# A change to a kernel

A Trainium2 kernel in Tile. Each change is traced through the code before it is run; then its result is given, and at the end why.

## The inputs

The reference program's inputs, by name, type and shape:

~~~text
x: float32 [32, 128, 128]
ctx_1024: float32 [32, 77, 128]
mask_Bx1xSxS2_ff1: float32 [32, 1, 128, 77]
L0_attn_Wq: float32 [128, 128]
L0_attn_Wk: float32 [128, 128]
L0_attn_Wv: float32 [128, 128]
L0_attn_Wo: float32 [128, 128]
L0_attn_gn_weight: float32 [128]
L0_attn_gn_bias: float32 [128]
L0_xattn_wq_w: float32 [128, 128]
L0_xattn_wq_b: float32 [128]
L0_xattn_wk_w: float32 [128, 128]
L0_xattn_wk_b: float32 [128]
L0_xattn_wv_w: float32 [128, 128]
L0_xattn_wv_b: float32 [128]
L0_xattn_wo_w: float32 [128, 128]
L0_xattn_wo_b: float32 [128]
L0_ffn_ln1_g: float32 [128]
L0_ffn_ln1_b: float32 [128]
L0_ffn_attn_w: float32 [128, 128]
L0_ffn_ln2_g: float32 [128]
L0_ffn_ln2_b: float32 [128]
L0_ffn_gate_w: float32 [8, 128]
L0_ffn_gate_proj: float32 [8, 512, 128]
L0_ffn_up_proj: float32 [8, 512, 128]
L0_ffn_down_proj: float32 [8, 128, 512]
L1_attn_W_write: float32 [128, 128]
L1_attn_W_read: float32 [128, 128]
L1_attn_decay: float32 []
L1_attn_log_alpha: float32 []
L1_xattn_Wq: float32 [128, 128]
L1_xattn_Wk: float32 [128, 128]
L1_xattn_Wv: float32 [128, 128]
L1_xattn_Wp: float32 [128, 128]
L1_xattn_bp: float32 [128]
L1_xattn_lq1: float32 [4]
L1_xattn_lk1: float32 [4]
L1_xattn_lq2: float32 [4]
L1_xattn_lk2: float32 [4]
L1_xattn_subln_w: float32 [8]
L1_ffn_Wg: float32 [8, 128]
L1_ffn_W1: float32 [8, 256, 128]
L1_ffn_W2: float32 [8, 128, 256]
L1_ffn_W3: float32 [8, 256, 128]
~~~

## The kernel

This version passes the check below. Parts that the changes do not touch are left out, as marked.

~~~python
import math
from contextlib import ExitStack
import numpy as np
import concourse.bass as bass
import concourse.tile as tile
from concourse import mybir
from concourse._compat import with_exitstack
F32 = mybir.dt.float32
I32 = mybir.dt.int32
U32 = mybir.dt.uint32
AF = mybir.ActivationFunctionType
ALU = mybir.AluOpType
AX = mybir.AxisListType
P = 128
B, S, D = 32, 128, 128
S2 = 78
G = 4
NG = B // G
NE = 8
CAP = B * S // NE
I0, I1 = 512, 256
STEPS = 16
DX = D + NE
KT = 26
HALF = 16
NT = 2 * HALF + NE - 1
WROW = 2 * I0 + (I0 // P) * D
# ... lines 28 to 30 left out
WMATS = [
    "L0_attn_Wq", "L0_attn_Wk", "L0_attn_Wv", "L0_attn_Wo",
    "L0_xattn_wq_w", "L0_xattn_wk_w", "L0_xattn_wo_w", "L0_ffn_attn_w",
    "L1_attn_W_write", "L1_attn_W_read",
    "L1_xattn_Wq", "L1_xattn_Wk", "L1_xattn_Wp",
# ... lines 36 to 42 left out
def shape_constants():
# ... lines 44 to 47 left out
    cols["before"] = (p[:, None] < p[None, :]) * 1.0
    cols["blk16"] = (p[:, None] // 16 == p[None, :] // 16) / 16.0
    cols["lag"] = np.maximum(p[None, :] - 1 - p[:, None], 0)
    cols["parity"] = np.broadcast_to(
# ... lines 52 to 63 left out
    cols["iota8"] = np.broadcast_to(np.arange(NE)[None, :], (P, NE))
    cols["iota32"] = np.broadcast_to(np.arange(32)[None, :], (P, 32))
    cols["before16"] = (p[:, None] // 16 == p[None, :] // 16) & (p[:, None] < p[None, :])
    cols["lower16"] = (p[:, None] // 16 < p[None, :] // 16) / 16.0
    cols["tile_no"] = np.broadcast_to(np.arange(NT)[None, :], (P, NT))
    cols["quad"] = p[:, None] // 32 == np.arange(4)[None, :]
    cols["token"] = p[:, None] + P * (2 * np.arange(16)[None, None, :] + np.arange(2)[None, :, None]).reshape(1, B)
    cols["eps"] = np.full((P, 1), EPS)
    at, parts, n = {}, [], 0
    for name, v in cols.items():
        v = np.asarray(v, np.float32)
        at[name] = (n, n + v.shape[1])
        parts.append(v)
# ... lines 77 to 82 left out
def search_steps():
# ... lines 84 to 87 left out
    return np.ascontiguousarray(np.broadcast_to(steps.reshape(1, -1), (P, 3 * STEPS)).astype(np.int32))
@with_exitstack
def kernel_body(ctx: ExitStack, tc: tile.TileContext, a: dict, at: dict):
    nc = tc.nc
    cp = ctx.enter_context(tc.tile_pool(name="const", bufs=1))
    st = ctx.enter_context(tc.tile_pool(name="stream", bufs=2))
    wk = ctx.enter_context(tc.tile_pool(name="work", bufs=2))
    sm = ctx.enter_context(tc.tile_pool(name="small", bufs=4))
# ... lines 96 to 102 left out
    def bank3(name):
        return bank(name).rearrange("p (b f) -> p b f", b=G)
    cst = cp.tile(list(a["consts"].shape), F32, name="cst")
    nc.sync.dma_start(cst, a["consts"])
    wm = cp.tile([P, len(WMATS), P], F32, name="wm")
    nc.sync.dma_start(wm, a["wmats"])
    vec = cp.tile([P, len(VECS)], F32, name="vec")
# ... lines 110 to 112 left out
    def w_(name):
        return wm[:, WMATS.index(name), :]
# ... lines 115 to 118 left out
    dmat = cp.tile([P, 8, P], F32, name="dmat")
    wv = cp.tile([P, 2, P], F32, name="wv")
    rows = cp.tile([P, 2, P], F32, name="rows")
    lam_in = cp.tile([P, 4, 4], F32, name="lam_in")
    router = cp.tile([P, 2, NE], F32, name="router")
# ... lines 124 to 144 stand in the diff
    nc.sync.dma_start(lam_in, a["lams"])
    nc.sync.dma_start(router, a["router"])
    halves = range(B // HALF)
    table = a["experts0"].rearrange("e p w -> (e p) w")
# ... lines 149 to 155 stand in the diff
        done = []
        for j in range(0, NT, G):
            n = min(G, NT - j)
            done.append(nc.sync.dma_start(xslot[i][j * P : (j + n) * P, :].rearrange("(j p) d -> p j d", p=P), zero[:, :n, :]))
        cleared.append(done)
    pick = [cp.tile([P, 2, NE, HALF], F32, name=f"pick{i}") for i in halves]
    share = [cp.tile([P, HALF, 2], F32, name=f"share{i}") for i in halves]
    place = [cp.tile([P, 2, HALF], I32, name=f"place{i}") for i in halves]
    which = [cp.tile([P, NT], I32, name=f"which{i}") for i in halves]
    score = cp.tile([P, 2, NE, B // 2], F32, name="score")
    xrow = dr.tile([B * S, DX], F32, name="xrow")
    total = dr.tile([B * S, D], F32, name="total")
    slots = dr.tile([NE * CAP], I32, name="slots")
    steps = cp.tile([P, STEPS, 3], I32, name="steps")
    nc.sync.dma_start(steps, a["steps"].rearrange("p (n k) -> p n k", k=3))
    gam = cp.tile([P, 1], F32, name="gam")
    nc.scalar.activation(gam, v_("decay"), AF.Sigmoid)
    lgam = cp.tile([P, 1], F32, name="lgam")
    nc.scalar.activation(lgam, gam, AF.Ln)
    mem = cp.tile([P, P], F32, name="mem")
    nc.scalar.activation(mem, c_("lag"), AF.Exp, scale=lgam)
    nc.vector.tensor_mul(mem, mem, c_("before"))
    alpha = cp.tile([P, 1], F32, name="alpha")
    nc.scalar.activation(alpha, v_("log_alpha"), AF.Exp)
    lprod = cp.tile([P, 2, 4], F32, name="lprod")
    lpair = lam_in.rearrange("p (m t) j -> p m t j", t=2)
    nc.vector.tensor_mul(lprod, lpair[:, :, 0, :], lpair[:, :, 1, :])
    lsum = cp.tile([P, 2], F32, name="lsum")
    nc.vector.tensor_reduce(lsum, lprod, AX.X, ALU.add)
    lexp = cp.tile([P, 2], F32, name="lexp")
    nc.scalar.activation(lexp, lsum, AF.Exp)
    lam = cp.tile([P, 1], F32, name="lam")
    nc.vector.tensor_scalar(lam, lexp[:, 0:1], lexp[:, 1:2], LAMBDA_INIT, ALU.subtract, ALU.add)
    subw = cp.tile([P, 1], F32, name="subw")
    nc.vector.tensor_scalar(subw, v_("subln"), 1.0 - LAMBDA_INIT, None, ALU.mult)
    nlam = cp.tile([P, 1], F32, name="nlam")
    nc.vector.tensor_scalar(nlam, lam, -1.0, None, ALU.mult)
    wp1 = cp.tile([P, P], F32, name="wp1")
    nc.vector.tensor_scalar(wp1, w_("L1_xattn_Wp"), subw, None, ALU.mult)
    pbias = bank("pbias")[:, :P]
    nc.tensor.matmul(pbias, lhsT=v_("L0_xattn_wv_b").broadcast_to([P, P]), rhs=w_("L0_xattn_wo_w"), start=True, stop=True)
    nc.vector.tensor_add(rows[:, 0, :], rows[:, 0, :], pbias)
    def rsqrt(var, n, name):
        r = sm.tile([P, n], F32, tag=f"rs{n}", name=name)
        nc.scalar.activation(r, var, AF.Sqrt, bias=c_("eps"))
        nc.vector.reciprocal(r, r)
        return r
    def layernorm(out, x, name, apply="vector"):
        bs = sm.tile([P, G, 6], F32, tag="bst", name=f"bs_{name}")
        mv = sm.tile([P, G, 2], F32, tag="bmv", name=f"mv_{name}")
        for b in range(G):
            nc.vector.bn_stats(bs[:, b, :], x[:, b, :])
            nc.vector.bn_aggr(mv[:, b, :], bs[:, b, :])
        r = rsqrt(mv[:, :, 1], G, f"r_{name}")
        if apply == "scalar":
            nb = sm.tile([P, G], F32, tag="lnb", name=f"nb_{name}")
            nc.vector.scalar_tensor_tensor(nb, mv[:, :, 0], -1.0, r, ALU.mult, ALU.mult)
            for b in range(G):
                nc.scalar.activation(out[:, b, :], x[:, b, :], AF.Identity, bias=nb[:, b : b + 1], scale=r[:, b : b + 1])
# ... lines 215 to 219 left out
    def transposed(x, name, scale=None, bias=None, out=None, width=D):
        pt = bank3(f"pt_{name}")
        for b in range(G):
            nc.tensor.transpose(pt[:, b, :], x[:, b, :width], ident)
        if out is None:
            out = wk.tile([P, G, S], F32, tag="xT", bufs=3, name=f"xT_{name}")
        if scale is None and bias is None:
            nc.scalar.copy(out, pt)
        else:
            nc.scalar.activation(
                out, pt, AF.Identity, bias=0.0 if bias is None else bias, scale=1.0 if scale is None else scale
            )
        return out
    def per_tile(xT, weight, name):
        po = bank3(f"po_{name}")
        for b in range(G):
            nc.tensor.matmul(po[:, b, :], lhsT=xT[:, b, :], rhs=weight, start=True, stop=True)
        return po
    def new_x(name, tag="xn", bufs=3):
        return st.tile([P, G, D], F32, tag=tag, bufs=bufs, name=name)
# ... lines 240 to 265 stand in the diff
                qT[:, b0 : b0 + 2, :].unsqueeze(2).broadcast_to([P, 2, 2, S]),
                c_("qmask").unsqueeze(1).unsqueeze(3).broadcast_to([P, 2, 2, S]),
                ALU.mult,
            )
            pscs = [pair("rsc") for _ in range(2)]
            for i in range(2):
                for p in range(4):
                    pr = slice(32 * p, 32 * p + 32)
                    nc.tensor.matmul(
                        pscs[p // 2][:, p % 2, i * 256 : i * 256 + 256],
                        lhsT=kT[pr, b0 + i, :],
                        rhs=qm[pr, i, :, :],
# ... lines 278 to 281 left out
            for k in range(2):
                rt = wk.tile([P, 2, 2, 2 * S], F32, tag="pT", bufs=3, name="rt")
                nc.vector.tensor_mul(
                    rt,
                    pscs[k].rearrange("p k (b f) -> p k b f", b=2),
                    dmat[:, 4 * k : 4 * k + 4, :]
                    .rearrange("p (k h) s -> p k (h s)", k=2)
                    .unsqueeze(2)
# ... lines 290 to 311 stand in the diff
            pm[:, : 2 * G], lhsT=c_("blk16"), rhs=mv.rearrange("p b t -> p (b t)"), start=True, stop=True
        )
        gm = sm.tile([P, G, 2], F32, tag="gm", name="gm")
        nc.vector.tensor_copy(gm, pm[:, : 2 * G].rearrange("p (b t) -> p b t", t=2))
        dv = sm.tile([P, G], F32, tag="dv", name="dv")
# ... lines 317 to 321 left out
        nc.vector.tensor_add(var, pd2[:, :G], gm[:, :, 1])
        r = rsqrt(var, G, "gn_r")
        sc = sm.tile([P, G], F32, tag="gsc", name="gsc")
        nc.vector.tensor_scalar(sc, r, v_("L0_attn_gn_weight"), None, ALU.mult)
# ... lines 326 to 338 stand in the diff
        pv = bank("pvc")[:, : 3 * P].rearrange("p (t d) -> p t d", t=3)
        for t in range(3):
            nc.tensor.matmul(
                pv[: 4 * KT, t, :],
                lhsT=c4[:, b].rearrange("p h k -> p (h k)")[:, t::3],
                rhs=wv[:, layer, :],
# ... lines 345 to 351 stand in the diff
    def attend(chunk, vb, num, den):
        for out, lhs in ((num, vb), (den, vmask)):
            for t in range(3):
                for j in range(4):
                    js = slice(32 * j, 32 * j + 32)
                    nc.tensor.matmul(
                        out[js, :],
                        lhsT=lhs[: 4 * KT, t, js],
                        rhs=chunk(j, t),
                        start=(t == 0),
# ... lines 362 to 369 stand in the diff
        qT = wk.tile([P, G, S], F32, tag="qT", name="cqT")
        nc.scalar.activation(
# ... lines 372 to 380 stand in the diff
            nc.gpsimd.tensor_tensor(
                km,
                kT[:, b, :].unsqueeze(1).broadcast_to([P, 4, S2]),
                c_("kmask0").unsqueeze(2).broadcast_to([P, 4, S2]),
                ALU.mult,
            )
            ph = wk.tile([P, 16, S2], F32, tag="prob", bufs=3, name="prob0")
            pscs = [pair("csc") for _ in range(2)]
            for r in range(4):
                rr = slice(32 * r, 32 * r + 32)
                nc.tensor.matmul(
                    pscs[r // 2][:, r % 2, : 4 * S2], lhsT=qT[rr, b, :], rhs=km[rr, :, :], start=True, stop=True
                )
            for k in range(2):
                nc.vector.tensor_mul(
                    ph[:, 8 * k : 8 * k + 8, :].rearrange("p (r h) k -> p r h k", r=2),
                    pscs[k][:, :, : 4 * S2].rearrange("p r (h k) -> p r h k", h=4),
                    mk[:, b, :].unsqueeze(1).unsqueeze(1).broadcast_to([P, 2, 4, S2]),
                )
            z = wk.tile([P, 16, S2], F32, tag="prob", bufs=3, name="z")
            nc.vector.tensor_scalar(z, ph, 0.0, NEG_INF, ALU.is_equal, ALU.mult)
            nc.gpsimd.tensor_tensor(ph, ph, z, ALU.add)
            mx = sm.tile([P, 16], F32, tag="mx", name="mx0")
            nc.vector.tensor_reduce(mx, ph, AX.X, ALU.max)
            nc.gpsimd.tensor_tensor(ph, ph, mx.unsqueeze(2).broadcast_to([P, 16, S2]), ALU.subtract)
            return ph
        def reads(b, ph):
# ... lines 408 to 421 left out
            acc = bank3("pav0")
            attend(lambda j, t: pT[: 4 * KT, j // 2, j % 2, t, :], vbs[b], acc[:, 0, :], acc[:, 1, :])
            rd = wk.tile([P, S], F32, tag="rd", name="rd0")
            nc.vector.reciprocal(rd, acc[:, 1, :])
            nc.vector.tensor_mul(oT[:, b, :], acc[:, 0, :], rd)
        pr = weights(0)
        for b in range(G):
            yield
# ... lines 430 to 436 stand in the diff
        nc.vector.tensor_add(xb, po, xb)
        x2 = new_x(f"x2_{g}", tag="x2", bufs=2)
        layernorm(x2, xb, "l0x")
        return x2
    sent = [[] for _ in halves]
    z2s = {}
    def route(g, x2):
# ... lines 444 to 449 stand in the diff
        nc.vector.tensor_add(h, po, x2)
# ... lines 451 to 456 stand in the diff
        pl = bank("pl")[:, : G * NE].rearrange("p (b e) -> p b e", e=NE)
        for b in range(G):
            nc.tensor.matmul(pl[:, b, :], lhsT=tT[:, b, :], rhs=router[:, 0, :], start=True, stop=True)
        lg = sm.tile([P, G, NE], F32, tag="lg", name="lg")
        nc.vector.tensor_copy(lg, pl)
        tv = sm.tile([P, G, NE], F32, tag="tv", name="tv")
        ti = sm.tile([P, G, NE], U32, tag="ti", name="ti")
        for b in range(G):
            nc.vector.max(tv[:, b, :], lg[:, b, :])
            nc.vector.max_index(ti[:, b, :], tv[:, b, :], lg[:, b, :])
        tf = sm.tile([P, G, 2], F32, tag="tf", name="tf")
        nc.vector.tensor_copy(tf, ti[:, :, 0:2])
        ew = share[half][:, at0 : at0 + G, :]
        nc.vector.tensor_sub(ew, tv[:, :, 0:2], tv[:, :, 0:1].broadcast_to([P, G, 2]))
        nc.scalar.activation(ew, ew, AF.Exp)
        dn = sm.tile([P, G], F32, tag="dn", name="dn")
        nc.vector.tensor_add(dn, ew[:, :, 0], ew[:, :, 1])
        nc.vector.reciprocal(dn, dn)
        nc.vector.tensor_mul(ew, ew, dn.unsqueeze(2).broadcast_to([P, G, 2]))
        for k in range(2):
            nc.vector.tensor_tensor(
                pick[half][:, k, :, at0 : at0 + G],
                c_("iota8").unsqueeze(2).broadcast_to([P, NE, G]),
                tf[:, :, k].unsqueeze(1).broadcast_to([P, NE, G]),
                ALU.is_equal,
            )
    def dispatch(half):
        sel = wk.tile([P, NE, HALF], F32, tag="sel", bufs=1, name="sel")
        nc.vector.tensor_add(sel, pick[half][:, 0], pick[half][:, 1])
# ... lines 486 to 488 left out
        nc.vector.tensor_tensor_scan(rank, ones, pt, 0.0, ALU.mult, ALU.add)
# ... lines 490 to 493 left out
        full = sm.tile([P, 1], I32, tag="full", bufs=1, name="full")
        nc.vector.tensor_scalar(full, po[:, 1:2], 16.0, 127.0, ALU.mult, ALU.add)
# ... lines 496 to 502 left out
        nc.vector.tensor_scalar(off, first_tile, float(P), po[:, 0:1], ALU.mult, ALU.add)
        nc.vector.tensor_scalar(rank, rank, off, -1.0, ALU.add, ALU.add)
# ... lines 505 to 507 left out
        for k in range(2):
            nc.vector.tensor_mul(sel, pick[half][:, k], spot)
            with nc.allow_low_precision(reason="one term is a whole number and the others are zero"):
                nc.vector.tensor_reduce(place[half][:, k, :], sel.rearrange("p e b -> p b e"), AX.X, ALU.add)
# ... lines 512 to 517 left out
        nc.vector.tensor_scalar(which[half], pw, float(P * (NE - 1)), c_("token")[:, 0:1], ALU.min, ALU.add)
        for b in range(HALF):
            for k in range(2):
                put = nc.gpsimd.indirect_dma_start(
                    out=xslot[half],
                    out_offset=bass.IndirectOffsetOnAxis(ap=place[half][:, k, b : b + 1].bitcast(U32), axis=0),
                    in_=z2s[(half * HALF + b) // G][:, b % G, :],
                    in_offset=None,
                )
                after(put, cleared[half])
                for other in sent[half]:
                    tc.declare_no_dep(put.ins, other.ins, reason="no two choices share a slot")
                sent[half].append(put)
            if b % 4 == 3:
                yield
    def sorted_experts(half):
        yield from dispatch(half)
        done = []
        for j0 in range(0, NT, G):
            n = min(G, NT - j0)
            xs = wk.tile([P, G, D], F32, tag="ye", bufs=3, name="xs0")
            get = nc.sync.dma_start(xs[:, :n, :], xslot[half][j0 * P : (j0 + n) * P, :].rearrange("(j p) d -> p j d", p=P))
            after(get, sent[half])
            pt = bank3("pt_xs")
            for j in range(n):
                nc.tensor.transpose(pt[:, j, :], xs[:, j, :], ident)
            xT = wk.tile([P, G, S], F32, tag="tT", bufs=2, name="tT0")
# ... lines 545 to 552 stand in the diff
                    out_offset=None,
                    in_=table,
                    in_offset=bass.IndirectOffsetOnAxis(ap=which[half][:, j0 + j : j0 + j + 1].bitcast(U32), axis=0),
                )
                pg, pu = bank("pg"), bank("pu")
                for i, po in enumerate((pg, pu)):
# ... lines 559 to 561 left out
                            po[:, cs], lhsT=w[:, i * I0 + c * P : i * I0 + (c + 1) * P], rhs=xT[:, j, :], start=True, stop=True
                        )
                sg = wk.tile([P, I0], F32, tag="t2", bufs=4, name="sg")
                nc.scalar.activation(sg, pg, AF.Silu)
# ... lines 566 to 585 stand in the diff
            for k in range(2):
                nc.gpsimd.indirect_dma_start(
                    out=both[:, k, :],
                    out_offset=None,
                    in_=yslot[half],
                    in_offset=bass.IndirectOffsetOnAxis(ap=place[half][:, k, at0 + b : at0 + b + 1].bitcast(U32), axis=0),
                )
            for k in range(2):
# ... lines 594 to 600 stand in the diff
        xT = wk.tile([P, G, S + 1], F32, tag="xTm", bufs=1, name="xTm")
        nc.gpsimd.memset(xT[:, :, 0:1], 0.0)
        transposed(x3, "mem", out=xT[:, :, 1:])
        pv = per_tile(xT[:, :, 1:], w_("L1_attn_W_write"), "mv")
        v = wk.tile([P, G, D], F32, tag="t2", bufs=4, name="mval")
        nc.scalar.copy(v, pv)
        pm = bank3("pm")
        for b in range(G):
# ... lines 609 to 614 stand in the diff
        rT = wk.tile([P, G, S], F32, tag="xT", bufs=3, name="rT")
        nc.scalar.copy(rT, pr)
        po = per_tile(rT, w_("L1_attn_W_read"), "mr")
# ... lines 618 to 634 stand in the diff
        kms = [wk.tile([P, 2, 8, S2], F32, tag="prob", bufs=3, name="km1") for _ in range(2)]
        km = [kms[b // 2][:, b % 2] for b in range(G)]
        for b in range(G):
            nc.gpsimd.tensor_tensor(
                km[b],
                kT[:, b, :].unsqueeze(1).broadcast_to([P, 8, S2]),
                c_("kmask1").unsqueeze(2).broadcast_to([P, 8, S2]),
                ALU.mult,
            )
        vbs = [values(c4, b, 1) for b in range(G)]
        mx = wk.tile([P, 4, G, 2, 4], F32, tag="mx1", name="mx1")
        for b in range(G):
            for k in range(2):
                pscs = [pair("dsc") for _ in range(2)]
                for w in range(4):
                    rr = slice(32 * w, 32 * w + 32)
                    nc.tensor.matmul(
                        pscs[w // 2][:, w % 2, : 4 * S2],
                        lhsT=qT[rr, b, :],
# ... lines 654 to 657 left out
                for m in range(2):
                    nc.vector.tensor_reduce(
                        mx[:, 2 * m : 2 * m + 2, b, k, :],
                        pscs[m][:, :, : 4 * S2].rearrange("p r (h k) -> p r h k", h=4),
# ... lines 662 to 664 left out
            yield
# ... lines 666 to 669 left out
        def weights(b):
            pTs = [wk.tile([P, 2, 2, 3, S], F32, tag="pT", bufs=3, name="pT1") for _ in range(2)]
            for k in range(2):
                pts = [pair("dst") for _ in range(2)]
                fold = c_("fold")[:, (2 * b + k) * 4 * KT : (2 * b + k + 1) * 4 * KT]
                for t in range(3):
                    for w in range(4):
                        rr = slice(32 * w, 32 * w + 32)
                        nc.tensor.matmul(
                            pts[w // 2][: 4 * KT, w % 2, t * S : (t + 1) * S],
                            lhsT=km[b][rr, 4 * k : 4 * k + 4, :].rearrange("p h k -> p (h k)")[:, t::3],
                            rhs=qT[rr, b, :],
# ... lines 682 to 701 left out
        def reads(b, pTs):
            acc = bank("pav1").rearrange("p (m n s) -> p m n s", m=2, n=2)
            for m in range(2):
                attend(
                    lambda j, t: pTs[m][: 4 * KT, j % 2, j // 2, t, :], vbs[b], acc[:, m, 0, :], acc[:, m, 1, :]
                )
            rd = wk.tile([P, 2, S], F32, tag="rd2", name="rd1")
            nc.vector.reciprocal(rd, acc[:, :, 1, :])
            nc.vector.tensor_mul(rd, acc[:, :, 0, :], rd)
            nc.vector.scalar_tensor_tensor(oT[:, b, :], rd[:, 1, :], nlam, rd[:, 0, :], ALU.mult, ALU.add)
# ... lines 712 to 717 stand in the diff
        nc.tensor.matmul(ps2, lhsT=c_("blk8"), rhs=sq.rearrange("p b s -> p (b s)"), start=True, stop=True)
        rms = wk.tile([P, G * S], F32, tag="t2", bufs=4, name="rms")
# ... lines 720 to 732 stand in the diff
            nc.tensor.matmul(pl[:, b, :], lhsT=x5T[:, b, :], rhs=router[:, 1, :], start=True, stop=True)
        nc.vector.tensor_copy(both[:, :, D:], pl)
        nc.vector.tensor_copy(
            score[:, :, :, g * G // 2 : (g + 1) * G // 2].rearrange("p j e i -> p i j e"),
# ... lines 737 to 739 left out
        nc.sync.dma_start(xrow[rows_g, :].rearrange("(b s) d -> s b d", s=S), both)
        nc.sync.dma_start(total[rows_g, :].rearrange("(b s) d -> s b d", s=S), x5)
    tk = None
    def small(shape, dtype, name, bufs=1):
        return tk.tile(shape, dtype, tag=name, bufs=bufs, name=name)
# ... lines 745 to 748 left out
    def choose():
        pt = bank3("pt_score")
        for j in range(2):
            nc.tensor.transpose(pt[:, j, :], score[:, j, :, :].rearrange("p e i -> p (e i)"), ident)
        sT = wk.tile([P, 2 * P], F32, tag="qT", name="sT")
        nc.vector.tensor_copy(sT, pt[:, 0:2, :].rearrange("p j s -> p (j s)"))
        enough = CAP / 16 - 1 / 32
        def count(out, op, scalar, total):
            nc.vector.tensor_scalar(out, sT, scalar, None, op, ALU.add, accum_out=total)
        hit = wk.tile([P, 2 * P], F32, tag="t2", bufs=4, name="hit")
        c0 = small([P, 1], F32, "c0")
        count(hit, ALU.is_ge, 0.0, c0)
        tot = summed(c_("blk16"), c0, 1, "sign")
        key = small([P, 1], I32, "key")
        nc.vector.tensor_scalar(key, tot, enough, -1.0, ALU.is_lt, ALU.mult)
        cand = small([P, 3], I32, "cand", 2)
        nc.vector.tensor_tensor(cand, steps[:, 0, :], key.broadcast_to([P, 3]), ALU.bitwise_xor)
        for n in range(STEPS):
            sh, k = max(29 - 2 * n, 0), 3 if n < STEPS - 1 else 1
            cnt = small([P, 3], F32, "cnt", 2)
# ... lines 769 to 771 left out
            gain = small([P, 3], F32, "gain", 2)
            nc.vector.tensor_scalar(gain[:, :k], tot, enough, float(1 << sh), ALU.is_ge, ALU.mult)
            up = small([P, 1], I32, "up", 2)
            with nc.allow_low_precision(reason="sums of a few powers of two"):
                nc.vector.tensor_reduce(up, gain[:, :k], AX.X, ALU.add)
            if n < STEPS - 1:
                cand = small([P, 3], I32, "cand", 2)
                nc.vector.scalar_tensor_tensor(
                    cand, steps[:, n + 1, :], up, key.broadcast_to([P, 3]), ALU.bitwise_xor, ALU.bitwise_xor
# ... lines 781 to 783 left out
        above = wk.tile([P, 2 * P], F32, tag="qT", name="above")
        same = wk.tile([P, 2 * P], F32, tag="qm", bufs=1, name="same")
        cc = small([P, 2], F32, "cc")
        count(above, ALU.is_gt, least, cc[:, 0:1])
        count(same, ALU.is_equal, least, cc[:, 1:2])
        need = small([P, 1], F32, "need")
        nc.vector.tensor_scalar(need, summed(c_("blk16"), cc[:, 0:1], 1, "above"), -16.0, float(CAP), ALU.mult, ALU.add)
        off = small([P, 2], F32, "off")
        nc.vector.tensor_copy(off, summed(c_("before16"), cc, 2, "off"))
        ra = wk.tile([P, 2 * P], F32, tag="t2", bufs=4, name="ra")
        rs = wk.tile([P, 2 * P], F32, tag="t2", bufs=4, name="rs")
        one = wk.tile([P, 2 * P], F32, tag="t2", bufs=4, name="one")
# ... lines 796 to 802 stand in the diff
        nc.vector.tensor_scalar(rs, rs, off[:, 1:2], need, ALU.add, ALU.min)
        nc.vector.scalar_tensor_tensor(ra, ra, off[:, 0:1], rs, ALU.add, ALU.add)
        nc.vector.tensor_mul(ra, ra, keep)
        pp = bank3("pt_place")
# ... lines 807 to 809 left out
    def strength(taken):
        flat = score.rearrange("p j e i -> p e j i")
        part = small([P, NE], F32, "part", 2)
# ... lines 813 to 815 left out
        t8 = small([NE, 1], F32, "t8")
        nc.vector.tensor_reduce(t8, pT[:NE, :P], AX.X, ALU.max)
        dg = small([NE, NE], F32, "dg")
        nc.vector.tensor_scalar(dg, ident[:NE, :NE], t8, -1.0, ALU.mult, ALU.mult)
        pb = bank("pb2")[:, :NE]
# ... lines 821 to 827 stand in the diff
        nc.scalar.activation(w, w, AF.Exp)
        nc.gpsimd.tensor_tensor(w, w, taken, ALU.mult)
        part = small([P, NE], F32, "part", 2)
        nc.vector.tensor_reduce(part, w.rearrange("p j e i -> p e j i"), AX.XY, ALU.add)
        inv = small([P, NE], F32, "inv")
        nc.vector.reciprocal(inv, summed(ones, part, NE, "sum"))
# ... lines 834 to 846 stand in the diff
        for q in range(2):
            es = slice(4 * q, 4 * q + 4)
            po = bank("pslot")[:, :64]
            for j in range(2):
                ol = wk.tile([P, H, 4, 16], F32, tag="pT", bufs=3, name="ol")
                nc.vector.tensor_tensor(
                    ol.rearrange("p i e x -> p e i x"),
                    lo[:, j, es, :].unsqueeze(3).broadcast_to([P, 4, H, 16]),
                    c_("iota32")[:, :16].unsqueeze(1).unsqueeze(1).broadcast_to([P, 4, H, 16]),
# ... lines 856 to 858 left out
                nc.gpsimd.tensor_tensor(flat, flat, token[:, j, :].unsqueeze(2).broadcast_to([P, H, 64]), ALU.mult)
                for k in range(2):
                    ks = slice(k * H // 2, (k + 1) * H // 2)
                    oh = wk.tile([P, H // 2, 4, 32], F32, tag="prob", bufs=3, name="oh")
                    nc.vector.tensor_tensor(
                        oh.rearrange("p i e x -> p e i x"),
                        hi[:, j, es, ks].unsqueeze(3).broadcast_to([P, 4, H // 2, 32]),
                        c_("iota32").unsqueeze(1).unsqueeze(1).broadcast_to([P, 4, H // 2, 32]),
                        ALU.is_equal,
                    )
                    for i in range(H // 2):
                        nc.tensor.matmul(
                            po,
                            lhsT=oh[:, i].rearrange("p e x -> p (e x)"),
                            rhs=ol[:, k * H // 2 + i].rearrange("p e x -> p (e x)"),
                            start=(j == 0 and k == 0 and i == 0),
                            stop=(j == 1 and k == 1 and i == H // 2 - 1),
                        )
            own = small([P, 4, 16], F32, "own", 2)
            nc.vector.tensor_tensor(
                own, po.rearrange("p (e x) -> p e x", e=4), c_("quad").unsqueeze(2).broadcast_to([P, 4, 16]), ALU.mult
            )
            ids = small([P, 16], I32, "ids", 2)
            with nc.allow_low_precision(reason="one term is a whole number and the others are zero"):
                nc.vector.tensor_reduce(ids, own.rearrange("p e x -> p x e"), AX.X, ALU.add)
            part = slots[4 * q * CAP : 4 * (q + 1) * CAP]
            nc.sync.dma_start(part.rearrange("(p x) -> p x", x=16), ids)
            ix = small([P, 4, 4], I32, "ix", 2)
            nc.sync.dma_start(ix, part.rearrange("(e p t) -> p e t", e=4, t=4))
            index.append(ix)
        return index, taken
    def moe1(index, taken):
        nh = I1 // P
        wts = []
        for e in range(0, NE, 2):
            w = wk.tile([P, 2, 2 * I1 + nh * D], F32, tag="wt", bufs=3, name="wt1")
# ... lines 895 to 897 left out
        for e in range(0, NE, 2):
            xs = wk.tile([P, 2, 4, DX], F32, tag="pT", bufs=3, name="xs")
# ... lines 900 to 910 left out
        ntop, inv = strength(taken)
        before = []
        for e in range(NE):
            xs = rows_of[e]
            tT = wk.tile([P, G, S], F32, tag="xT", bufs=3, name="tT1")
            transposed(xs, "x5b", out=tT, width=D)
            gate = small([P, 4], F32, "gate", 2)
            nc.scalar.activation(gate, xs[:, :, D + e], AF.Exp, bias=ntop[:, e : e + 1])
            nc.vector.tensor_scalar(gate, gate, inv[:, e : e + 1], None, ALU.mult)
            hts = []
            for c in range(I1 // P):
# ... lines 922 to 928 left out
                hts.append(sg)
            pd = bank3("pd1")
            for t in range(4):
                for c in range(I1 // P):
                    nc.tensor.matmul(
                        pd[:, t, :], lhsT=hts[c][:, t * S : (t + 1) * S], rhs=wts[e][:, 2 * I1 + c * D : 2 * I1 + (c + 1) * D],
                        start=(c == 0), stop=(c == I1 // P - 1),
                    )
            ye = wk.tile([P, G, D], F32, tag="ye", bufs=3, name="ye")
            nc.vector.tensor_tensor(ye, pd, gate.unsqueeze(2).broadcast_to([P, 4, D]), ALU.mult)
            now = []
            for t in range(4):
                add = nc.gpsimd.indirect_dma_start(
                    out=total,
                    out_offset=bass.IndirectOffsetOnAxis(ap=index[e // 4][:, e % 4, t : t + 1].bitcast(U32), axis=0),
                    in_=ye[:, t, :],
                    in_offset=None,
                    compute_op=ALU.add,
                )
                after(add, before)
                for other in now:
                    tc.declare_no_dep(add.ins, other.ins, reason="rows of one expert differ")
                now.append(add)
            before = now
        for g in range(NG):
            yg = pre("ysum")
            get = nc.sync.dma_start(yg, total[g * G * S : (g + 1) * G * S, :].rearrange("(b s) d -> s b d", s=S))
            after(get, before)
            y = new_x(f"out_{g}")
            layernorm(y, yg, "l1f", apply="scalar")
            nc.sync.dma_start(x_out[g], y)
    def after(inst, others):
        for other in others:
# ... lines 962 to 1005 stand in the diff
def laid_out(i):
    natural = {"L0_xattn_wq_w", "L0_xattn_wk_w", "L0_xattn_wo_w"}
    packed, at, dmat = shape_constants()
    x = i["x"].reshape(B * S, D)
    last_again = np.minimum(np.arange(S2), S2 - 2)
    d = {"x": x, "mask": i["mask_Bx1xSxS2_ff1"].reshape(B, S, S2 - 1)[:, :, last_again]}
    d["ctxT"] = np.transpose(i["ctx_1024"][:, last_again], (2, 0, 1))
    d["wmats"] = np.stack([i[n] if n in natural else i[n].T for n in WMATS], axis=1)
    named = dict(i, subln=np.tile(i["L1_xattn_subln_w"], 16))
    named["decay"] = np.broadcast_to(i["L1_attn_decay"].reshape(1), (P,))
    named["log_alpha"] = np.broadcast_to(i["L1_attn_log_alpha"].reshape(1), (P,))
    d["vecs"] = np.stack([named[n] for n in VECS], axis=1)
    d["rows"] = np.broadcast_to(np.stack([i["L0_xattn_wo_b"], i["L1_xattn_bp"]])[None], (P, 2, P))
    d["lams"] = np.broadcast_to(np.stack([i[n] for n in LAMS])[None], (P, 4, 4))
    d["wv"] = np.stack([i["L0_xattn_wv_w"], i["L1_xattn_Wv"].T], axis=1)
    d["router"] = np.stack([i["L0_ffn_gate_w"].T, i["L1_ffn_Wg"].T], axis=1)
    for layer, (gate, up, down) in enumerate(
        (("L0_ffn_gate_proj", "L0_ffn_up_proj", "L0_ffn_down_proj"), ("L1_ffn_W1", "L1_ffn_W3", "L1_ffn_W2"))
    ):
        w = i[down]
        w = np.transpose(w.reshape(NE, D, w.shape[2] // P, P), (0, 3, 2, 1)).reshape(NE, P, -1)
        d[f"experts{layer}"] = np.concatenate([np.transpose(i[gate], (0, 2, 1)), np.transpose(i[up], (0, 2, 1)), w], axis=2)
    d["consts"], d["dmat"], d["steps"] = packed, dmat, search_steps()
    return {k: np.ascontiguousarray(v) for k, v in d.items()}, at
def kernel(**inputs):
    import concourse.bacc as bacc
    from concourse.bass_utils import run_bass_kernel_spmd
    data, at = laid_out({k: np.asarray(v) for k, v in inputs.items()})
# ... lines 1034 to 1038 left out
    aps["out"] = nc.dram_tensor("out_0", (B * S, D), F32, kind="ExternalOutput").ap()
# ... lines 1040 to 1042 left out
    return r.results[0]["out_0"].reshape(B, S, D)
~~~

## The check

Each version is built for the chip and then run in the instruction-level simulator with its race detector on. The run must end, and the outputs must be finite and agree with the reference within bounds. A version can fail by a data race, a semaphore race, a deadlock, NaN or inf, wrong values, a read of memory that it has not written, or a refusal by the build. The simulator fills memory that was never written with NaN and refuses most reads of bytes that still belong to an earlier tile. Tile gives a tile its slot at its first write; tiles of one tag take their slots in the order in which the code first writes them, while other ready work may be reordered; a deadlock over slots is found when the kernel is built.

## Change 1, to the kernel above

~~~diff
--- before.py
+++ after.py
@@ -124,21 +124,20 @@
     x_in = a["x"].rearrange("(g b s) d -> g s b d", b=G, s=S)
     x_out = a["out"].rearrange("(g b s) d -> g s b d", b=G, s=S)
     loaded = {}
-    def context_rows(g):
+    def load_x(g):
+        xg = st.tile([P, G, D], F32, tag="xg", name=f"xg{g}")
+        nc.sync.dma_start(xg, x_in[g])
+        loaded[g] = xg
+    def load_context(g):
         c4 = st.tile([P, G, 4, S2], F32, tag="c4", bufs=1, name=f"c4{g}")
         for h in range(4):
             nc.sync.dma_start(c4[:, :, h, :], a["ctxT"][:, g * G : (g + 1) * G, :])
         return c4
-    def load(g):
-        xg = st.tile([P, G, D], F32, tag="xg", name=f"xg{g}")
-        nc.sync.dma_start(xg, x_in[g])
-        cT = st.tile([P, G, S2], F32, tag="cT", bufs=3, name=f"cT{g}")
-        nc.sync.dma_start(cT, a["ctxT"][:, g * G : (g + 1) * G, :])
-        c4 = context_rows(g)
+    def load_mask(g):
         mk = st.tile([P, G, S2], F32, tag="mk", name=f"mk{g}")
         nc.sync.dma_start(mk, a["mask"][g * G : (g + 1) * G].rearrange("b s k -> s b k"))
-        loaded[g] = (xg, cT, mk, c4)
-    load(0)
+        return mk
+    load_x(0)
     nc.sync.dma_start(dmat, a["dmat"].rearrange("p (h t) -> p h t", h=8))
     nc.sync.dma_start(wv, a["wv"])
     nc.sync.dma_start(rows, a["rows"])
@@ -149,7 +148,7 @@
     xslot = [dr.tile([NT * P, D], F32, name=f"xslot{i}") for i in halves]
     yslot = [dr.tile([NT * P, D], F32, name=f"yslot{i}") for i in halves]
     accrow = dr.tile([NG, P, G, D], F32, name="accrow")
-    zero = cp.tile([P, G, D], F32, name="zero")
+    zero = st.tile([P, G, D], F32, tag="z2", bufs=HALF // G, name="zero")
     nc.gpsimd.memset(zero, 0.0)
     cleared = []
     for i in halves:
@@ -240,26 +239,27 @@
     def pre(name):
         return st.tile([P, G, D], F32, tag="pre", bufs=2, name=name)
     def retention(g):
-        xg = loaded[g][0]
+        xg = loaded[g]
+        if g + 1 < NG:
+            load_x(g + 1)
         xT3 = transposed(xg, "x")
         xT = xT3.rearrange("p b s -> p (b s)")
         pq = bank("pq")
         nc.tensor.matmul(pq, lhsT=w_("L0_attn_Wq"), rhs=xT, start=True, stop=True)
-        qT = wk.tile([P, G, S], F32, tag="qT", name="rqT")
+        qT = wk.tile([P, G, S], F32, tag="rq", name="rqT")
         nc.scalar.copy(qT, pq.rearrange("p (b s) -> p b s", b=G))
         pk = bank("pk")
         nc.tensor.matmul(pk, lhsT=w_("L0_attn_Wk"), rhs=xT, start=True, stop=True)
-        kT = wk.tile([P, G, S], F32, tag="qT", name="rkT")
+        kT = wk.tile([P, G, S], F32, tag="rq", name="rkT")
         nc.scalar.copy(kT, pk.rearrange("p (b s) -> p b s", b=G))
         pv = per_tile(xT3, w_("L0_attn_Wv"), "rv")
         par = c_("parity").rearrange("p (t f) -> p t f", t=2)
-        py = bank3("py")
+        vz = wk.tile([P, 2, G, D], F32, tag="vz", bufs=1, name="vz")
+        for t in range(2):
+            nc.vector.tensor_mul(vz[:, t], pv, par[:, t, :].unsqueeze(1).broadcast_to([P, G, D]))
+        yield
+        yr = wk.tile([P, G, S], F32, tag="yr", bufs=1, name="yr")
         for b0 in range(0, G, 2):
-            vz = wk.tile([P, 2, 2, D], F32, tag="vz", bufs=1, name="vz")
-            for t in range(2):
-                nc.vector.tensor_mul(
-                    vz[:, :, t, :], pv[:, b0 : b0 + 2, :], par[:, t, :].unsqueeze(1).broadcast_to([P, 2, D])
-                )
             qm = wk.tile([P, 2, 2, S], F32, tag="qm", bufs=1, name="qm")
             nc.gpsimd.tensor_tensor(
                 qm,
@@ -290,22 +290,25 @@
                     .broadcast_to([P, 2, 2, 2 * S]),
                 )
                 rts.append(rt)
+            py = bank3("py")
             for i in range(2):
                 for t in range(2):
                     for p in range(4):
                         pr = slice(32 * p, 32 * p + 32)
                         nc.tensor.matmul(
-                            py[pr, b0 + i, :],
-                            lhsT=vz[:, i, t, pr],
+                            py[pr, i, :],
+                            lhsT=vz[:, t, b0 + i, pr],
                             rhs=rts[p // 2][:, p % 2, i, t * S : (t + 1) * S],
                             start=(t == 0),
                             stop=(t == 1),
                             skip_group_check=True,
                         )
+            nc.scalar.copy(yr[:, b0 : b0 + 2, :], py[:, :2, :])
+            yield
         bs = sm.tile([P, G, 6], F32, tag="bst", name="gn_bs")
         mv = sm.tile([P, G, 2], F32, tag="bmv", name="gn_mv")
         for b in range(G):
-            nc.vector.bn_stats(bs[:, b, :], py[:, b, :])
+            nc.vector.bn_stats(bs[:, b, :], yr[:, b, :])
             nc.vector.bn_aggr(mv[:, b, :], bs[:, b, :])
         pm = bank("gn_pm")
         nc.tensor.matmul(
@@ -326,13 +329,14 @@
         bi = sm.tile([P, G], F32, tag="gbi", name="gbi")
         nc.vector.tensor_mul(bi, gm[:, :, 0], sc)
         nc.vector.tensor_scalar(bi, bi, -1.0, v_("L0_attn_gn_bias"), ALU.mult, ALU.add)
+        yield
         yn = wk.tile([P, G, S], F32, tag="xT", bufs=3, name="yn")
         for b in range(G):
-            nc.scalar.activation(yn[:, b, :], py[:, b, :], AF.Identity, bias=bi[:, b : b + 1], scale=sc[:, b : b + 1])
+            nc.scalar.activation(yn[:, b, :], yr[:, b, :], AF.Identity, bias=bi[:, b : b + 1], scale=sc[:, b : b + 1])
         po = per_tile(yn, w_("L0_attn_Wo"), "ro")
         y = pre("ry")
         nc.vector.tensor_add(y, po, xg)
-        x1 = new_x(f"x1_{g}")
+        x1 = new_x(f"x1_{g}", tag="x1", bufs=2)
         layernorm(x1, y, "l0a")
         return x1
     def values(c4, b, layer):
@@ -345,7 +349,7 @@
                 start=True,
                 stop=True,
             )
-        vb = st.tile([P, 3, P], F32, tag="vb", bufs=2 * G, name="vb")
+        vb = st.tile([P, 3, P], F32, tag="vb", bufs=6, name="vb")
         nc.vector.tensor_mul(vb[: 4 * KT], pv[: 4 * KT], vmask[: 4 * KT])
         return vb
     vmask = c_("vmask").rearrange("p (t d) -> p t d", t=3)
@@ -362,8 +366,7 @@
                         stop=(t == 2),
                         skip_group_check=True,
                     )
-    def cross0(g, x1, vbs):
-        cT, mk = loaded[g][1:3]
+    def cross0(g, x1, c4, mk):
         xT = transposed(x1, "c0")
         pq = bank("cpq")
         nc.tensor.matmul(pq, lhsT=w_("L0_xattn_wq_w"), rhs=xT.rearrange("p b s -> p (b s)"), start=True, stop=True)
@@ -372,9 +375,10 @@
             qT, pq.rearrange("p (b s) -> p b s", b=G), AF.Identity, bias=v_("L0_xattn_wq_b")
         )
         pk = bank("cpk")[:, : G * S2]
-        nc.tensor.matmul(pk, lhsT=w_("L0_xattn_wk_w"), rhs=cT.rearrange("p b k -> p (b k)"), start=True, stop=True)
+        nc.tensor.matmul(pk, lhsT=w_("L0_xattn_wk_w"), rhs=c4[:, :, 0, :], start=True, stop=True)
         kT = wk.tile([P, G, S2], F32, tag="ckT", name="ckT")
         nc.scalar.activation(kT, pk.rearrange("p (b k) -> p b k", b=G), AF.Identity, bias=v_("L0_xattn_wk_b"))
+        vbs = [values(c4, b, 0) for b in range(G)]
         oT = wk.tile([P, G, S], F32, tag="oT", name="oT0")
         def weights(b):
             km = wk.tile([P, 4, S2], F32, tag="km", name="km0")
@@ -430,7 +434,8 @@
             ahead = weights(b + 1) if b + 1 < G else None
             reads(b, pr)
             pr = ahead
-        yield
+        return oT
+    def joined0(g, x1, oT):
         po = per_tile(oT, w_("L0_xattn_wo_w"), "c0")
         xb = pre("c0xb")
         nc.gpsimd.tensor_tensor(xb, x1, rows[:, 0, :].unsqueeze(1).broadcast_to([P, G, D]), ALU.add)
@@ -444,6 +449,7 @@
         half, at0 = divmod(g * G, HALF)
         z = new_x("z1")
         layernorm(z, x2, "ln1")
+        yield
         zT = transposed(z, "ln1", scale=v_("L0_ffn_ln1_g"), bias=v_("L0_ffn_ln1_b"))
         po = per_tile(zT, w_("L0_ffn_attn_w"), "fa")
         h = pre("fh")
@@ -451,6 +457,7 @@
         z2 = st.tile([P, G, D], F32, tag="z2", bufs=HALF // G, name=f"z2_{g}")
         layernorm(z2, h, "ln2")
         z2s[g] = z2
+        yield
         tT = transposed(z2, "ln2", scale=v_("L0_ffn_ln2_g"), bias=v_("L0_ffn_ln2_b"))
         nc.gpsimd.tensor_tensor(h, x2, h, ALU.add)
         nc.sync.dma_start(accrow[g], h)
@@ -545,8 +552,10 @@
             nc.scalar.activation(
                 xT[:, :n, :], pt[:, :n, :], AF.Identity, bias=v_("L0_ffn_ln2_b"), scale=v_("L0_ffn_ln2_g")
             )
-            pd = bank3("pd")
+            y = wk.tile([P, G, D], F32, tag="y0", bufs=2, name="y0")
             for j in range(n):
+                if j % 2 == 0:
+                    pd = bank3("pd")
                 w = wk.tile([P, WROW], F32, tag="wt", bufs=3, name="wt")
                 nc.gpsimd.indirect_dma_start(
                     out=w,
@@ -566,20 +575,19 @@
                 nc.vector.tensor_mul(sg, sg, pu)
                 for c in range(I0 // P):
                     nc.tensor.matmul(
-                        pd[:, j, :],
+                        pd[:, j % 2, :],
                         lhsT=sg[:, c * P : (c + 1) * P],
                         rhs=w[:, 2 * I0 + c * D : 2 * I0 + (c + 1) * D],
                         start=(c == 0),
                         stop=(c == I0 // P - 1),
                     )
-                if j % 2:
+                if j % 2 or j == n - 1:
+                    nc.scalar.copy(y[:, j - j % 2 : j + 1, :], pd[:, : j % 2 + 1, :])
                     yield
-            y = wk.tile([P, G, D], F32, tag="ye", bufs=3, name="y0")
-            nc.scalar.copy(y[:, :n, :], pd[:, :n, :])
             nc.sync.dma_start(yslot[half][j0 * P : (j0 + n) * P, :].rearrange("(j p) d -> p j d", p=P), y[:, :n, :])
     def combined(g):
         half, at0 = divmod(g * G, HALF)
-        acc = st.tile([P, G, D], F32, tag="facc", bufs=2, name="facc")
+        acc = st.tile([P, G, D], F32, tag="facc", bufs=1, name="facc")
         nc.sync.dma_start(acc, accrow[g])
         for b in range(G):
             both = wk.tile([P, 2, D], F32, tag="two", bufs=4, name="two")
@@ -594,7 +602,9 @@
                 nc.vector.scalar_tensor_tensor(
                     acc[:, b, :], both[:, k, :], share[half][:, at0 + b, k : k + 1], acc[:, b, :], ALU.mult, ALU.add
                 )
-        x3 = new_x(f"x3_{g}", tag="x3", bufs=2)
+            if b == 1:
+                yield
+        x3 = new_x(f"x3_{g}", tag="x3", bufs=1)
         layernorm(x3, acc, "l0f")
         return x3
     def memory(g, x3):
@@ -609,6 +619,7 @@
             nc.tensor.matmul(pm[:, b, :], lhsT=xT[:, b, 0:S], rhs=xT[:, b, 1:], start=True, stop=True)
         am = wk.tile([P, G, S], F32, tag="t2", bufs=4, name="am")
         nc.vector.tensor_mul(am, pm, mem.unsqueeze(1).broadcast_to([P, G, S]))
+        yield
         pr = bank3("pr")
         for b in range(G):
             nc.tensor.matmul(pr[:, b, :], lhsT=v[:, b, :], rhs=am[:, b, :], start=True, stop=True)
@@ -618,17 +629,17 @@
         y = pre("my")
         nc.gpsimd.tensor_tensor(y, x3, x3, ALU.add)
         nc.vector.scalar_tensor_tensor(y, po, alpha, y, ALU.mult, ALU.add)
-        x4 = new_x(f"x4_{g}")
+        x4 = new_x(f"x4_{g}", tag="x4", bufs=2)
         layernorm(x4, y, "l1a")
         return x4
-    def cross1(g, x4, cT, c4):
+    def cross1(g, x4, c4):
         xT = transposed(x4, "c1")
         pq = bank("dpq")
         nc.tensor.matmul(pq, lhsT=w_("L1_xattn_Wq"), rhs=xT.rearrange("p b s -> p (b s)"), start=True, stop=True)
         qT = wk.tile([P, G, S], F32, tag="qT", name="dqT")
         nc.scalar.copy(qT, pq.rearrange("p (b s) -> p b s", b=G))
         pk = bank("dpk")[:, : G * S2]
-        nc.tensor.matmul(pk, lhsT=w_("L1_xattn_Wk"), rhs=cT.rearrange("p b k -> p (b k)"), start=True, stop=True)
+        nc.tensor.matmul(pk, lhsT=w_("L1_xattn_Wk"), rhs=c4[:, :, 0, :], start=True, stop=True)
         kT = wk.tile([P, G, S2], F32, tag="ckT", name="dkT")
         nc.scalar.copy(kT, pk.rearrange("p (b k) -> p b k", b=G))
         oT = wk.tile([P, G, S], F32, tag="oT", name="oT1")
@@ -712,6 +723,8 @@
         for b in range(G):
             reads(b, weights(b))
             yield
+        return oT
+    def joined1(g, x4, oT):
         sq = wk.tile([P, G, S], F32, tag="t2", bufs=4, name="sq")
         nc.scalar.activation(sq, oT, AF.Square)
         ps2 = bank("prms")
@@ -720,13 +733,15 @@
         nc.scalar.activation(rms, ps2, AF.Sqrt, bias=c_("eps"))
         nc.vector.reciprocal(rms, rms)
         nc.vector.tensor_mul(oT, oT, rms.rearrange("p (b s) -> p b s", b=G))
+        yield
         po = per_tile(oT, wp1, "c1")
         xb = pre("c1xb")
         nc.gpsimd.tensor_tensor(xb, x4, rows[:, 1, :].unsqueeze(1).broadcast_to([P, G, D]), ALU.add)
         nc.vector.tensor_add(xb, po, xb)
-        both = st.tile([P, G, DX], F32, tag="x5", bufs=2, name="x5")
+        both = st.tile([P, G, DX], F32, tag="x5", bufs=1, name="x5")
         x5 = both[:, :, :D]
         layernorm(x5, xb, "l1x")
+        yield
         x5T = transposed(x5, "x5")
         pl = bank("pl1")[:, : G * NE].rearrange("p (b e) -> p b e", e=NE)
         for b in range(G):
@@ -796,7 +811,7 @@
         nc.gpsimd.memset(one, 1.0)
         nc.vector.tensor_tensor_scan(ra, one, above, 0.0, ALU.mult, ALU.add)
         nc.vector.tensor_tensor_scan(rs, one, same, 0.0, ALU.mult, ALU.add)
-        keep = small([P, 2 * P], F32, "keep")
+        keep = wk.tile([P, 2 * P], F32, tag="oT", name="keep")
         nc.vector.tensor_scalar(keep, rs, off[:, 1:2], need, ALU.add, ALU.is_le)
         nc.vector.tensor_mul(keep, keep, same)
         nc.vector.tensor_add(keep, keep, above)
@@ -821,7 +836,7 @@
         nc.tensor.matmul(pb, lhsT=ones[:NE, :], rhs=dg, start=True, stop=True)
         ntop = small([P, NE], F32, "ntop")
         nc.vector.tensor_copy(ntop, pb)
-        w = small([P, 2, NE, B // 2], F32, "wt")
+        w = wk.tile([P, 2, NE, B // 2], F32, tag="oT", name="wtop")
         wide = ntop.unsqueeze(2).broadcast_to([P, NE, B // 2])
         for j in range(2):
             nc.gpsimd.tensor_tensor(w[:, j], score[:, j], wide, ALU.add)
@@ -834,13 +849,13 @@
         return ntop, inv
     def gathered(place):
         H = B // 2
-        pi = small([P, 2, NE, H], I32, "pi")
+        pi = st.tile([P, 2, NE, H], I32, tag="z2", bufs=HALF // G, name="pi")
         nc.vector.tensor_scalar(pi, place, -1.0, None, ALU.add)
-        taken = small([P, 2, NE, H], F32, "taken")
+        taken = st.tile([P, 2, NE, H], F32, tag="z2", bufs=HALF // G, name="taken")
         nc.vector.tensor_scalar(taken, place, 0.5, None, ALU.is_ge)
-        hi = small([P, 2, NE, H], I32, "hi")
+        hi = st.tile([P, 2, NE, H], I32, tag="z2", bufs=HALF // G, name="hi")
         nc.vector.tensor_scalar(hi, pi, 4, None, ALU.arith_shift_right)
-        lo = small([P, 2, NE, H], I32, "lo")
+        lo = st.tile([P, 2, NE, H], I32, tag="z2", bufs=HALF // G, name="lo")
         nc.vector.tensor_scalar(lo, pi, 15, None, ALU.bitwise_and)
         token = c_("token").rearrange("p (j i) -> p j i", j=2)
         index = []
@@ -962,44 +977,62 @@
             tc.add_manual_dep(
                 inst.ins, other.ins.name, mybir.DependencyInfo(mybir.DependencyClass.Sync, mybir.DependencyReason.DATA)
             )
-    def load_context(g):
-        cT = st.tile([P, G, S2], F32, tag="cT", bufs=3, name=f"cTb{g}")
-        nc.sync.dma_start(cT, a["ctxT"][:, g * G : (g + 1) * G, :])
-        return cT, context_rows(g)
-    def first(g):
-        if g + 1 < NG:
-            load(g + 1)
-        x1 = retention(g)
+    held, routed = {}, set()
+    def before0(g):
+        held["in", g] = load_context(g), load_mask(g)
+        held["x1", g] = yield from retention(g)
+    def cross_0(g):
+        held["oT", g] = yield from cross0(g, held["x1", g], *held.pop(("in", g)))
+    def after0(g):
+        x2 = joined0(g, held.pop(("x1", g)), held.pop(("oT", g)))
         yield
-        x2 = yield from cross0(g, x1, [values(loaded[g][3], b, 0) for b in range(G)])
+        yield from route(g, x2)
+        routed.add(g)
+    def before1(g):
+        x3 = yield from combined(g)
         yield
-        route(g, x2)
-    context = {}
-    def last(g):
-        x3 = combined(g)
-        yield
-        x4 = memory(g, x3)
-        yield
-        cT, c4 = context.pop(g)
-        if g + 1 < NG:
-            context[g + 1] = load_context(g + 1)
-        yield from cross1(g, x4, cT, c4)
-    def chain(stage, groups):
-        for g in groups:
-            yield from stage(g)
+        held["in", g] = load_context(g)
+        held["x4", g] = yield from memory(g, x3)
+    def cross_1(g):
+        held["oT", g] = yield from cross1(g, held["x4", g], held.pop(("in", g)))
+    def after1(g):
+        yield from joined1(g, held.pop(("x4", g)), held.pop(("oT", g)))
+    def chain(*stages):
+        for stage in stages:
+            yield from stage
             yield
     def weave(*streams):
         streams = list(streams)
         while streams:
             for s in list(streams):
-                if next(s, streams) is streams:
-                    streams.remove(s)
-    low, high = range(NG // 2), range(NG // 2, NG)
-    weave(chain(first, low))
-    weave(chain(first, high), sorted_experts(0))
-    context[0] = load_context(0)
-    weave(chain(last, low), sorted_experts(1))
-    weave(chain(last, high))
+                for _ in range(s[1]):
+                    if next(s[0], streams) is streams:
+                        streams.remove(s)
+                        break
+    def some(half, n):
+        while (half + 1) * HALF // G - 1 not in routed:
+            yield
+        stream = sorting[half]
+        for _ in range(n):
+            if next(stream, stream) is stream:
+                return
+            yield
+    slots_of = [(0, g) for g in range(NG)] + [(1, g) for g in range(NG)]
+    crossing, before, behind = (cross_0, cross_1), (before0, before1), (after0, after1)
+    sorting = [sorted_experts(i) for i in halves]
+    runs = {4: 0, 5: 0, 6: 0, 8: 1, 9: 1, 10: 1}
+    weave((before[0](0), 1))
+    for n, (layer, g) in enumerate(slots_of):
+        side = []
+        if n:
+            side.append(behind[slots_of[n - 1][0]](slots_of[n - 1][1]))
+        if n + 1 < len(slots_of):
+            side.append(before[slots_of[n + 1][0]](slots_of[n + 1][1]))
+        streams = [(crossing[layer](g), 1), (chain(*side), 2)]
+        if n in runs:
+            streams.append((some(runs[n], 1000 if runs.get(n + 1) != runs[n] else 9), 2))
+        weave(*streams)
+    weave((after1(NG - 1), 1))
     tk = ctx.enter_context(tc.tile_pool(name="topk", bufs=1))
     index, taken = gathered(choose())
     moe1(index, taken)
~~~

### Trace

1. Hunks in order.
 - Loads: split into `load_x`, `load_context` and `load_mask`; tag cT disappears, c4 keeps bufs=1.
 - `zero` moves to st tag z2 (4 slots).
 - Retention: q/k move to tag rq; `vz` becomes [P,2,G,D]; `py` is a bank per pair of batches; copies go to `yr` (bufs=1); yields are added; x1 gets its own tag (2).
 - vb goes from 8 to 6 slots.
 - cross0/cross1: keys come from `c4[:, :, 0, :]`, and the tails split off as joined0/joined1.
 - route, combined and memory gain yields; facc and x3 go to 1 slot; x4 has its own tag (2); x5 goes to 1.
 - sorted_experts: `pd` per two tiles, `y` in its own tag y0 (2).
 - choose/strength/gathered: keep and w go into oT; pi, taken, hi and lo go into z2.
 - Driver: 16 slots of crossing, side chain and expert stream.

2. Driver, by hand. `weave((before[0](0), 1))` runs before0(0) alone. At n=0 the streams are cross_0(0) and chain(before0(1)). At n=1 they are cross_0(1) and chain(after0(0), before0(2)). At n=7: cross_0(7), after0(6), before1(0). At n=8: cross_1(0), after0(7), before1(1). At n=15: cross_1(7), after1(6); then after1(7). Each name in `held` is set one slot ahead: ("in",g) and ("x1",g) in slot g-1, popped in slots g and g+1. Layer 1 reuses ("in",0) at n=7, and layer 0 popped it at n=0. Key ("oT",7) from layer 0 is popped at n=8, before cross_1(7) sets it at n=15. No name is read before it is set.

3. Does the expert stream get its inputs? `runs` puts half 0 in n=4,5,6. At n=4 `some` yields until 3 is in `routed`, which after0(3) adds in that same slot, so it cannot spin for ever. It then takes 9 steps, because `runs.get(5)` equals 0; n=6 takes 1000, which finishes the half. combined(0) is traced at n=7, after every `yslot[0]` write. Half 1 has 7 routed at n=8 and finishes at n=10; combined(4) is traced at n=11. The DRAM tiles therefore have writers traced before readers.

4. Can z2 deadlock, now that `zero` takes one of four slots? First-write order is zero, z2_0, z2_1, z2_2, z2_3, z2_4 and so on. z2_3 needs `zero` released; its only readers are the clearing DMAs, traced at the start. z2_4 needs z2_0 released, whose last readers are the scatters of dispatch(0). dispatch yields 4 times (b=3,7,11,15), so all of it falls within the 9 steps of n=4, while z2_4 is written in after0(4) at n=5. z2_7 comes at n=8, after everything in half 0. pi, taken, hi and lo need z2_4..z2_7, whose scatters end by n=10. Four slots, at most four live; each is 1 KiB in a 2 KiB slot.

5. c4 has one slot, and load_context(g+1) runs in the slot of crossing g. Is any read of c4 g traced later than that? cross0 reads c4 in `rhs=c4[:, :, 0, :]` and in `vbs = [values(c4, b, 0) ...]`, both before its first yield, and the crossing stream is stepped first in each round. cross1 reads it in the pk matmul and `vbs = [values(c4, b, 1) ...]`, ahead of the loop that yields. The next load waits on those reads and nothing waits the other way.

6. Is the new matmul operand legal? The rhs is [P,4,78], stepping 312 elements between batches, and 312 columns fit one bank. The out is a flat [P,312]. The unchanged `rhs=km[rr, :, :]` likewise puts [32,4,78] into a flat `: 4 * S2`. All four h planes hold the same `ctxT` rows, so plane 0 equals the old cT.

7. Values in vb: 6 slots, four per crossing. Crossing g+1's third vb needs crossing g's first released, read in reads(0) one slot earlier. No cycle.

8. Retention numerics. `vz[:, t]` is [P,G,D] against pv [P,G,D], both t written before use. Then `lhsT=vz[:, t, b0 + i, pr]` is the same element as the old `vz[:, i, t, pr]`. In a quadrant of `py` the order is i=0 t=0 start, t=1, then i=1 t=0 start. The Trainium skill says a start clears bits, not data, across the bank in the written quadrants; i=0 is already complete then, so nothing is lost. `py[:, :2, :]` is fully written before the copy to `yr`, and batches 0..3 of `yr` are filled by two trips before bn_stats.

9. pd: groups j%2=0 and 1 are likewise finished one after another. NT=39 gives nine rounds of 4 and one of 3. In the last, j=2 takes a new `pd` and `j == n - 1` copies `y[:, 2:3]` from `pd[:, :1]`. At j=3 in a full round, `y[:, 2:4]` takes `pd[:, :2]`. Every written row of y precedes the store of `:n`.

10. Tiles held across the new yields, against their slots. x1: x1(n) and x1(n+1), with x1(n-1) released by after0 earlier in the same chain: 2 of 2. oT: n and n-1: 2 of 2. xg: g and g+1: 2. mk: 2. x4: 2. x3, facc, yr, x5: the chain is sequential, so 1. `h` in pre: 1 of 2. prob: cross0 peaks at ph, ph ahead and z, 3 of 3, and cross1's kms hold 2; only one crossing runs at a time and no side stage uses prob until gathered.

11. t2: memory now holds v and am over a yield while sorted_experts(1) writes sg tiles. v and am take 2 of 4; each sg is consumed by its own down matmuls, and slots come from a free pool, so the other two circulate. joined1's sq and rms end before memory starts in the chain. This closes on the live count. No printed PSUM bank stays live across a yield: pm is consumed by am, ps2 by rms, pd by the copy. The bank pool itself is in left-out lines.

12. Space in bytes per partition. Growth: rq 4096, vz 2048, yr 2048, x1 4096, x4 4096, y0 4096 = 20480. Shrinkage: zero 2048, cT 3744, vb 3072, facc 2048, x3 2048, x5 2176 = 15136. Net +5344 before topk, which loses keep 1024, w 1024 and four of 1024 = 6144. The end total falls by 800.

13. oT in choose/strength: keep and wtop are 1 KiB in 2 KiB slots, and oT1 of group 7 is finished in the last after1. Both are fully written before being read.

14. Weighing. No fault stands. The riskiest access is z2_4 over a slot still wanted by dispatch(0); `some(runs[n], ...)` with 9 steps at n=4 puts all the scatters ahead of it. What remains open is the unprinted PSUM pool and hidden tags. The forecast is that the version passes.

Verdict before the run: it passes the check (chance of passing: 83 in 100).

### Result

The version passed the check. It also gave the right result on a Trainium2 chip.

## Why change 1 passed

A near version read memory that it had not written, or went out of bounds:

~~~text
RuntimeError: Attempt to read data for sbuf tensor pick0_120 (id: 16) accessed memory that's partially uninitialized
~~~

From that version to this one:

~~~diff
--- before.py
+++ after.py
@@ -978,5 +978,5 @@
                 inst.ins, other.ins.name, mybir.DependencyInfo(mybir.DependencyClass.Sync, mybir.DependencyReason.DATA)
             )
-    held = {}
+    held, routed = {}, set()
     def before0(g):
         held["in", g] = load_context(g), load_mask(g)
@@ -988,4 +988,5 @@
         yield
         yield from route(g, x2)
+        routed.add(g)
     def before1(g):
         x3 = yield from combined(g)
@@ -1009,5 +1010,8 @@
                         streams.remove(s)
                         break
-    def some(stream, n):
+    def some(half, n):
+        while (half + 1) * HALF // G - 1 not in routed:
+            yield
+        stream = sorting[half]
         for _ in range(n):
             if next(stream, stream) is stream:
@@ -1017,5 +1021,5 @@
     crossing, before, behind = (cross_0, cross_1), (before0, before1), (after0, after1)
     sorting = [sorted_experts(i) for i in halves]
-    runs = {4: 0, 5: 0, 6: 0, 9: 1, 10: 1}
+    runs = {4: 0, 5: 0, 6: 0, 8: 1, 9: 1, 10: 1}
     weave((before[0](0), 1))
     for n, (layer, g) in enumerate(slots_of):
@@ -1027,6 +1031,5 @@
         streams = [(crossing[layer](g), 1), (chain(*side), 2)]
         if n in runs:
-            last_run = n + 1 not in runs
-            streams.append((some(sorting[runs[n]], 1000 if last_run else (8 if layer == 0 else 12)), 2))
+            streams.append((some(runs[n], 1000 if runs.get(n + 1) != runs[n] else 9), 2))
         weave(*streams)
     weave((after1(NG - 1), 1))
~~~

The place most easily broken is slot n=4, where `dispatch(0)` is woven with `after0(3)`. Its first step reads all of `pick[0]` (`nc.vector.tensor_add(sel, pick[half][:, 0], pick[half][:, 1])`), and group 3 writes the last four columns (`at0 = 12`) only in the final part of `route`.

In round 1 the side stream takes two steps: `joined0`, then `route` up to its first new yield. The expert stream comes next. In the near version it called `next` on `sorted_experts(0)` at once, so the read was traced before those columns had a writer. Tile orders accesses as traced, so it could not place the later write first. The message "sbuf tensor pick0_120 ... partially uninitialized" names that tile; columns 12..15 are likely the missing part, since it names no columns.

Here `while (half + 1) * HALF // G - 1 not in routed: yield` holds the stream until 3 is in `routed`, and `routed.add(g)` follows `yield from route(g, x2)`. The side stream's fourth step, in round 2, does that, and `some` proceeds in the same round. Half 1 waits likewise for 7, in n=8.

The deciding rule here, that the bytes of `pick[0]` which this `tensor_add` reads must be written before the read, comes from the checker's message; the ordering comes from the code.

The trace in hindsight. Step 3 decided it: it found that `after0(3)` adds 3 to `routed` in slot n=4 itself and that `some` waits for it. It used this only against endless spinning. No step names `pick`, whose columns of group 3 would be read unwritten without the wait, and step 14 called z2_4 the riskiest access instead. The figures 20480, 15136, +5344 and -800 bytes, nine rounds of 4 and one of 3, and four dispatch yields all recount. Steps 10, 11 and 14 lean on left-out lines for some tags and the PSUM pool; the pass settles that those slots build and run.

To carry over. When a change cuts a producer into generator steps and weaves it with a consumer of a shared tile, count the steps of the first rounds and find the line that holds the consumer until the producer's last write has been traced.
